# A change to a kernel

A Trainium2 kernel in raw Bass. Each change is traced through the code before it is run; then its result is given, and at the end why.

## The inputs

The reference program's inputs, by name, type and shape:

~~~text
x: float32 [4, 512, 128]
ctx_1024: float32 [4, 77, 128]
L0_xattn_Wq: float32 [128, 128]
L0_xattn_bq: float32 [128]
L0_xattn_Wk: float32 [128, 128]
L0_xattn_bk: float32 [128]
L0_xattn_Wv: float32 [128, 128]
L0_xattn_bv: float32 [128]
L0_xattn_Wo: float32 [128, 128]
L0_xattn_bo: float32 [128]
L0_ffn_w_router: float32 [8, 128]
L0_ffn_Wg: float32 [8, 256, 128]
L0_ffn_Wu: float32 [8, 256, 128]
L0_ffn_Wd: float32 [8, 128, 256]
L0_ffn_sg: float32 [256, 128]
L0_ffn_su: float32 [256, 128]
L0_ffn_sd: float32 [128, 256]
L1_attn_W_qkv: float32 [384, 128]
L1_xattn_ln_media_w: float32 [128]
L1_xattn_ln_media_b: float32 [128]
L1_xattn_ln_lat_w: float32 [128]
L1_xattn_ln_lat_b: float32 [128]
L1_xattn_Wq: float32 [128, 1024]
L1_xattn_bq: float32 [1024]
L1_xattn_Wkv: float32 [128, 2048]
L1_xattn_bkv: float32 [2048]
L1_xattn_Wout: float32 [1024, 128]
L1_xattn_bout: float32 [128]
L1_ffn_cn_w1: float32 [128, 128]
L1_ffn_cn_b1: float32 [128]
L1_ffn_cn_w2: float32 [128, 64]
L1_ffn_cn_b2: float32 [64]
L1_ffn_cn_w3: float32 [64, 32]
L1_ffn_cn_b3: float32 [32]
L1_ffn_cn_w4: float32 [32, 1]
L1_ffn_cn_b4: float32 [1]
L1_ffn_gc_w1: float32 [128, 64]
L1_ffn_gc_b1: float32 [64]
L1_ffn_gc_w2: float32 [64, 32]
L1_ffn_gc_b2: float32 [32]
L1_ffn_gc_w3: float32 [32, 1]
L1_ffn_gc_b3: float32 [1]
L1_ffn_adaptive_range: float32 [1]
~~~

## The kernel

This version passes the check below. Parts that the changes do not touch are left out, as marked.

~~~python
from contextlib import ExitStack
import concourse.bass as bass
from concourse import mybir
F32 = mybir.dt.float32
F32R = mybir.dt.float32r
U32 = mybir.dt.uint32
ACT = mybir.ActivationFunctionType
ALU = mybir.AluOpType
AX = mybir.AxisListType
P = 128
B, S, D = 4, 512, 128
NT = S // P
TILES = B * NT
CK = 77
NH = 16
DH = D // NH
DW = 64
INNER = NH * DW
NHP = NH // 2
PAIRS = B * NHP
KEYS = S + CK
KEYS_PAD = KEYS + 1
KB = (KEYS + P - 1) // P
# ... lines 24 to 33 left out
SCALE_W = DW ** -0.5
# ... lines 35 to 66 left out
def lane_a_tasks():
# ... lines 68 to 71 left out
        for kind, b in between0(tt):
# ... lines 73 to 76 left out
    t += [("qT", 0), ("qT", 1), ("xT", "D", B - 1)] + [("qkv", B - 1, i) for i in range(NT)] + [("qT", 2), ("latT", 0), ("qT", 3)]
    t += [("latT", b) for b in range(1, B)]
# ... lines 79 to 93 left out
        for kind, b in between0(tt):
# ... lines 95 to 102 left out
    for kind, b in (("kv", 0), ("kv", 1), ("oD", 0), ("kv", 2), ("oD", 1), ("oD", 2), ("kv", 3), ("oD", 3)):
# ... lines 104 to 107 left out
                t += [("back", 0), ("back", 1)]
            t += [("twist", c, b)]
    t += [("back", b) for b in range(B - 2, B)]
    return {key: n for n, key in enumerate(t)}
LA, LV = lane_a_tasks(), lane_v_tasks()
SLOTS = 2 * KB
STEPS = PAIRS
MAX_UNITS = {0: [0], 1: [1, 2], 2: [3, 4], 3: [5, 6], 4: [7], 5: [8, 9]}
def step_tasks(p):
    t = {}
    if p + 2 < PAIRS:
        t[0], t[3], t[5] = [("Q", p + 2)], [("K", p + 2)], [("Kt", p + 2)]
# ... lines 120 to 142 stand in the diff
        for slot in range(SLOTS):
            t += step_tasks(p).get(slot, [])
    return {key: n for n, key in enumerate(t + EPILOGUE)}
PJ = proj_tasks()
def decoder(nc, x, ctx, wq0, bq0, wk0, bk0, wv0, bv0, wo0, bo0, w_router, w_g, w_u, w_d, s_g, s_u, s_d, w_qkv,
            med_w, med_b, lat_w, lat_b, wq1, bq1, wkv1, bkv1, wout1, bout1,
            cw1, cb1_, cw2, cb2_, cw3, cb3_, cw4, cb4_, gw1, gb1, gw2, gb2, gw3, gb3, arange, out):
    es = ExitStack()
    with es:
        def sb(name, shape, dt=F32):
            return es.enter_context(nc.sbuf_tensor(name, shape, dt))
        def sem(name):
            return es.enter_context(nc.semaphore(name))
# ... lines 156 to 160 left out
        XT = sb("XT", [P, B, S])
        Y = sb("Y", [P, B, NT, D])
        big_at = nc.sbuf_base
        BIG = sb("BIG", [P, 6656])
# ... lines 165 to 169 left out
        MEDT = sb("MEDT", [P, B, KEYS_PAD - S])
# ... lines 171 to 174 left out
        ident = sb("ident", [P, P])
# ... lines 176 to 215 left out
        kse = sb("kse", [P, B])
        gsum = sb("gsum", [P, B])
        gact1, gact2 = sb("gact1", [64, B]), sb("gact2", [32, B])
        gth = sb("gth", [P, B])
        cA, cB = sb("cA", [P, 1]), sb("cB", [P, B])
        cbias = sb("cbias", [P, 2])
        QA = [[sb(f"QA{r}{h}", [P, S], F32R) for h in range(2)] for r in range(3)]
        KA = [[sb(f"KA{r}{h}", [P, KEYS_PAD], F32R) for h in range(2)] for r in range(3)]
        QB = [[sb(f"QB{r}{h}", [P, S], F32R) for h in range(2)] for r in range(3)]
        KBt = [[sb(f"KB{r}{h}", [P, KEYS_PAD], F32R) for h in range(2)] for r in range(3)]
        mxm = sb("mxm", [P, 2, 2, NT])
# ... lines 227 to 233 stand in the diff
        vflat = VXA[:].rearrange("p a j h d -> p (a j h d)")
        up_weights = vflat[:, 0:2 * NW].rearrange("p (a k d) -> p a k d", a=2, d=P)
        wgT, wuT, wdT = (vflat[:, NW * n:NW * n + NW].rearrange("p (k d) -> p k d", d=P) for n in range(3))
        def over(name, at, shape):
            return nc.alloc_sbuf_tensor_at(name, shape, F32R, offset=at)
        UPHI = over("UPHI", reg_at, [P, 2, EXPERTS * HB, P])
        UPLO = over("UPLO", vxa_at, [P, 2, EXPERTS * HB, P])
        XHI = over("XHI", reg_at + 4 * (6400 - 2 * S), [P, 2, S])
        XLO = over("XLO", xt_at, [P, B, S])
        WQHI, WQLO = over("WQHI", big_at + 4 * 5184, [P, INNER]), over("WQLO", wq1_at, [P, INNER])
        MEDHI, MEDLO = over("MEDHI", big_at + 4 * 6208, [P, B, KEYS_PAD - S]), over("MEDLO", medt_at, [P, B, KEYS_PAD - S])
        WKVHI, WKVLO = over("WKVHI", big_at + 4 * 3072, [P, 2 * INNER]), over("WKVLO", reg_at + 4 * (6400 - 2 * INNER), [P, 2 * INNER])
        LATHI, LATLO = over("LATHI", x_odd_at, [P, B, S]), over("LATLO", xt_at, [P, B, S])
        DG = Y[:].rearrange("p b t d -> p b (t d)")
        RBv = BIG[:, 0:2048].rearrange("p (b n) -> p b n", b=B)
        EX = BIG[:, 2048:6144].rearrange("p (r t n) -> p r t n", r=2, t=NT)
        GX = REG[:, 0:1024].rearrange("p (r n) -> p r n", r=2)
        SM = BIG[:, 0:2 * NH * CK].rearrange("p (r n) -> p r n", r=2)
        PT0 = BIG[0:CK, 2560:2560 + 2 * NH * P].rearrange("p (r h n) -> p r h n", r=2, h=NH)
        QT0 = vflat[:, 3 * NW:3 * NW + 2048].rearrange("p (b n) -> p b n", b=B)
        ctxT, k0T = (vflat[:, 3 * NW + n:3 * NW + n + B * CK].rearrange("p (b k) -> p b k", b=B) for n in (2048, 2048 + B * CK))
        ctxn = vflat[0:CK, 3 * NW + 2048 + 2 * B * CK:3 * NW + 2048 + 2 * B * CK + B * D].rearrange("p (b d) -> p b d", b=B)
        KBD = REG[:, 0:B * NH * CK].rearrange("p (b h k) -> p b h k", b=B, h=NH)
        bv1b = BIG[:, 5120:5120 + NHP * P].rearrange("p (c n) -> p c n", c=NHP)
        C0, C0T = Y, XT
        SG = BIG[:, 0:2048].rearrange("p (r n) -> p r n", r=4)
        HX = BIG[:, 2048:5120].rearrange("p (r k n) -> p r k n", r=3, k=HB)
        QD = X_EVEN[:].rearrange("p (b t) n -> p b t n", b=B)
        KD = Y
        VXv = vflat[:, 3 * NW:3 * NW + B * NT * (D + 1)].rearrange("p (b t n) -> p b t n", b=B, t=NT)
        SQ = vflat[:, 3 * NW + B * NT * (D + 1):3 * NW + B * NT * (D + 1) + 2 * NT * D].rearrange("p (a t n) -> p a t n", a=2, t=NT)
        NSQ = 2 * NT * NH
        sums_at = 3 * NW + B * NT * (D + 1) + 2 * NT * D
        SSQ = [vflat[:, sums_at + NSQ * b:sums_at + NSQ * b + NSQ] for b in range(B - 1)] + [BIG[:, 6520:6520 + NSQ]]
        KVB = BIG[:, 4096:4096 + B * (D + NH)].rearrange("p (b n) -> p b n", b=B)
# ... lines 269 to 275 stand in the diff
        H1 = BIG[:, 0:2048].rearrange("p (b n) -> p b n", b=B)
        H2 = BIG[:, 2048:4096].rearrange("p (b n) -> p b n", b=B)
        H3 = BIG[:, 4096:6144].rearrange("p (b n) -> p b n", b=B)
        TH = REG[:, 0:2048].rearrange("p (b n) -> p b n", b=B)
        CP = REG[:, 2048:4096].rearrange("p (b n) -> p b n", b=B)
        PS = es.enter_context(nc.psum_tensor("PS", [P, 8, 512], F32))
        def bank_a(n):
            return PS[:, 4 + n % 2, :]
        def bank_v(n):
            return PS[:, 6 + n % 2, :]
        x_in = [sem(f"x_in{b}") for b in range(B)]
        ctx_in, w0_in, moe_in, qkv_in, perc_in, cn_in, wkv_in = (sem(n) for n in ("ctx_in", "w0_in", "moe_in", "qkv_in", "perc_in", "cn_in", "wkv_in"))
# ... lines 288 to 294 left out
        wide_hi, wide_lo, lathi_ready, latlo_ready, med_ready = (sem(n) for n in ("wide_hi", "wide_lo", "lathi_ready", "latlo_ready", "med_ready"))
# ... lines 296 to 302 left out
        pj_full, pj_free, hi_ready = (sem(n) for n in ("pj_full", "pj_free", "hi_ready"))
        mu_full, mu_free, cm_ready = (sem(n) for n in ("mu_full", "mu_free", "cm_ready"))
        c_in = [sem(f"c_in{r}") for r in range(3)]
        sw_ready, pw_ready, pv_ready, on_ready = (sem(n) for n in ("sw_ready", "pw_ready", "pv_ready", "on_ready"))
# ... lines 307 to 318 left out
        def _(sp):
# ... lines 320 to 339 left out
            sp.dma_start(b1s[:, 1, :], bkv1[:, 0:NHP]).then_inc(perc_in, 16)
            sp.dma_start(b1s[:, 2, :], bkv1[:, NHP:2 * NHP]).then_inc(perc_in, 16)
# ... lines 342 to 356 left out
            for p in range(PAIRS):
                r = p % 3
                sp.wait_ge(pj_free, PJ["c", p] + 1)
                for h in range(2):
                    row = DW * (1 - h)
# ... lines 362 to 368 left out
        def _(pool):
            pool.memset(ident[:], 0.0).then_inc(consts, 1)
# ... lines 371 to 381 left out
            pool.affine_select(out=ident[:], in_=ident[:], compare_op=ALU.not_equal, fill=1.0, base=0,
# ... lines 383 to 393 left out
            def settled(ins):
                setup[0] += 1
                ins.then_inc(setup_done, 1)
                pool.wait_ge(setup_done, setup[0])
            def last_layers():
                pool.wait_ge(cn_in, N_CN)
                settled(pool.tensor_copy(cn4[0:32, :], w4col[:, 0:1].broadcast_to([32, P])))
                settled(pool.tensor_copy(gn3[:], w4col[:, 1:2].broadcast_to([32, P])))
# ... lines 402 to 410 left out
            settled(pool.tensor_copy(bv0b[:], b0s[:, 2:3].broadcast_to([P, P])))
            for r in range(3):
                for h in range(2):
                    lo = DW * (1 - h)
                    settled(pool.memset(QB[r][h][lo:lo + DW, :].bitcast(F32), 0.0))
                    settled(pool.memset(KBt[r][h][lo:lo + DW, :].bitcast(F32), 0.0))
            for r in range(3):
                for h in range(2):
                    lo = DW * (1 - h)
                    settled(pool.memset(KBt[r][h][lo:lo + 1, :].bitcast(F32), 1.0))
# ... lines 421 to 424 left out
            for b in range(1, B):
                pool.tensor_tensor(KBD[:, b], k0T[:, b, :].unsqueeze(1).broadcast_to([P, NH, CK]),
                                   hmask[:].unsqueeze(2).broadcast_to([P, NH, CK]), ALU.mult).then_inc(kbd_more, 1)
            pool.wait_ge(v_free, LV["cb0",] + 1)
            def residual0(b):
                pool.wait_ge(a_full, LA["xT", "B", b] + 1)
                pool.tensor_tensor(xtile("A", b), xtile("A", b), CB0[:].unsqueeze(1).broadcast_to([P, NT, D]), ALU.add).then_inc(xr_ready, 1)
# ... lines 432 to 437 left out
            def split_w(e):
                pool.wait_ge(uphi_ready, e + 1)
                blocks = slice(HB * e, HB * e + HB)
# ... lines 441 to 459 left out
            def invert(b):
                pool.wait_ge(ssq_ready, b + 1)
                pool.tensor_tensor(SSQ[b], SSQ[b], half_neg[:, 0:1].broadcast_to([P, NSQ]), ALU.pow).then_inc(pow_ready, 1)
# ... lines 463 to 466 left out
                    split_x(b + 2)
                if b < B - 1:
                    invert(b)
                if b == 0:
                    for n in range(3):
                        split_wide(n)
            for key in D_NORMS:
                if key == ("D", 3):
                    split_lat(0)
                    split_wide(3)
                    split_wide(4)
# ... lines 478 to 484 stand in the diff
                    split_lat(1)
            for b in range(2, B):
                split_lat(b)
            pool.wait_ge(v_free, LV["cb1",] + 1)
            for b in range(B):
                pool.wait_ge(x_ready, LN["lat", b] + 1)
                pool.tensor_tensor(xtile("D", b), xtile("D", b), CB1[:].unsqueeze(1).broadcast_to([P, NT, D]), ALU.add).then_inc(xr_ready, 1)
            last_layers()
            for p in range(STEPS):
                if p % NHP == 1 and p > 1:
                    rstd(("E", p // NHP - 1))
# ... lines 496 to 499 left out
        def _(act):
# ... lines 501 to 508 left out
            for b in range(B):
                act.wait_ge(x_in[b], 16)
                for t in range(NT):
                    tt = NT * b + t
                    act.activation(BIG[:, 2048 + 128 * tt:2048 + 128 * tt + 128], XS["0"][:, tt, :], ACT.Square,
# ... lines 514 to 542 left out
            for tt in range(TILES):
# ... lines 544 to 549 left out
                for kind, b in between0(tt):
                    if kind == "cT":
                        evac(("cT", b), C0T[:, b, :])
                    elif kind == "x":
                        input0(b)
                    elif kind == "q":
                        queries0(b)
                    elif kind == "media":
# ... lines 558 to 562 left out
                    elif kind == "xC":
# ... lines 564 to 570 left out
            for e in range(EXPERTS):
                blocks = slice(HB * e, HB * e + HB)
# ... lines 573 to 590 left out
            for n in range(B * EXPERTS * HB):
# ... lines 592 to 594 left out
                act.activation(SG[:, n % 4, :], PS[:, n % 2, :], ACT.Silu).then_inc(silu_ready, 1)
# ... lines 596 to 623 left out
            def latents(b):
                evac(("latT", b), LATT[:, b, :], func=ACT.Identity, scale=lnw[:, 2:3], bias=lnw[:, 3:4])
                act.wait_ge(a_free, LA["latT", b] + 1)
# ... lines 627 to 649 left out
            def hi(key, h):
                kind, p = key
                r, hp = p % 3, p % NHP
                n = PJ[key]
                own, other = slice(DW * h, DW * h + DW), slice(DW * (1 - h), DW * (1 - h) + DW)
                act.wait_ge(pj_full, n + 1)
                if p >= 3 and kind == "Q" and h == 0:
                    act.wait_ge(sw_ready, SLOTS * (p - 2))
                if kind == "Q":
                    dsts, width, bias = (QA[r][h][own, :], QB[r][h][own, :]), S, b1s[own, 0, hp:hp + 1]
                elif kind == "K":
                    dsts, width, bias = (KA[r][h][own, 0:S], KA[r][h][other, 0:S]), S, b1s[own, 1, hp:hp + 1]
                else:
                    dsts, width, bias = (KA[r][h][own, S:KEYS_PAD], KA[r][h][other, S:KEYS_PAD]), KEYS_PAD - S, b1s[own, 1, hp:hp + 1]
                for dst in dsts:
                    act.activation(dst, PS[own, 6 + n % 2, 0:width], ACT.Identity, bias=bias).then_inc(hi_ready, 1)
            for key in PROLOGUE:
                if key[0] in ("Q", "K", "Kt"):
                    for h in range(2):
                        hi(key, h)
                elif key[0] == "latT":
                    latents(key[1])
            for p in range(STEPS):
                tasks = step_tasks(p)
                for slot in range(SLOTS):
                    g = SLOTS * p + slot
                    j = slot % KB
# ... lines 677 to 680 left out
                    act.activation(PX[0:rows, g % 4, :], PS[0:rows, g % 2, :], ACT.Exp, scale=SCALE_W).then_inc(pw_ready, 1)
                    for key, h in splits(tasks, slot):
                        hi(key, h)
            act.wait_ge(on_ready, 2 * PAIRS)
# ... lines 685 to 687 left out
            global_layers = ((gact1[:], 64, ACT.Gelu, 1.0 / S, gnb[0:64, 0:1]), (gact2[:], 32, ACT.Gelu, 1.0, gnb[0:32, 1:2]),
# ... lines 689 to 705 left out
        def _(dve):
            count = [0]
            def link(ins):
                count[0] += 1
                ins.then_inc(dve_seq, 1)
                dve.wait_ge(dve_seq, count[0])
            def norm_stats(key, src, rows=P):
# ... lines 713 to 715 left out
                link(ins)
                for t in range(NT):
                    ins = dve.bn_aggr(out=mv[0:rows, n, t, :], in_=st[0:rows, n % 2, t, :])
                link(ins)
                dve.tensor_scalar_add(ve[0:rows, n, :], mv[0:rows, n, :, 1], LN_EPS).then_inc(var_ready, 1)
            def norm_apply(key, src, dst, rows=P):
                n = LN[key]
                dve.wait_ge(rstd_ready, n + 1)
                for t in range(NT):
                    ins = dve.tensor_scalar(dst[0:rows, t, :], src[0:rows, t, :], mv[0:rows, n, t, 0:1], rs[0:rows, n, t:t + 1],
                                            ALU.subtract, ALU.mult)
# ... lines 727 to 729 left out
            link(dve.tensor_scalar_mul(hmask_s[:], hmask[:], SCALE_N))
            for b in range(B):
                dve.wait_ge(sq_ready, NT * (b + 1))
                cols = slice(NT * b, NT * b + NT)
                dve.tensor_scalar_max(ss[:, cols], ss[:, cols], 1e-37).then_inc(ss_ready, 1)
            for b in range(B):
                dve.wait_ge(rn_ready, b + 1)
                dve.tensor_tensor(DG[:, b, :].rearrange("p (t n) -> p t n", t=NT), ident[:].unsqueeze(1).broadcast_to([P, NT, P]),
                                  rn[:, NT * b:NT * b + NT].unsqueeze(2).broadcast_to([P, NT, P]), ALU.mult).then_inc(diag_ready, 1)
            def sims(b):
                for j in range(NT):
                    n = NT * b + j
                    dve.wait_ge(a_free, LA["rb", b] + 1)
                    link(dve.tensor_scalar(GX[:, n % 2, :], RBv[:, b, :], rn[:, n:n + 1], 1.0 / COS_EPS, ALU.mult, ALU.min))
# ... lines 744 to 747 left out
                    dve.tensor_tensor(EX[:, b % 2, j, :], PS[:, j, :], GX[:, n % 2, :], ALU.mult).then_inc(sim_ready, 1)
            def out_a(b):
                n = LV["oA", b]
                cols = slice(NT * b, NT * b + NT)
                dve.wait_ge(exp_ready, NT * (b + 1))
                link(dve.reciprocal(rinv[:, cols], rsum[:, cols]))
                dve.wait_ge(v_full, n + 1)
                for t in range(NT):
                    ins = dve.scalar_tensor_tensor(Y[:, b, t, :], bank_v(n)[:, P * t:P * t + P], rinv[:, NT * b + t:NT * b + t + 1],
                                                   XS["0"][:, NT * b + t, :], ALU.mult, ALU.add)
                ins.then_inc(v_free, 1)
                dve.wait_ge(v_free, n + 1)
                link(dve.tensor_tensor(Y[:, b], Y[:, b], xtile("0", b), ALU.add))
                norm_stats(("A", b), Y[:, b])
            sims(0)
            def context0():
# ... lines 764 to 768 left out
                dve.tensor_tensor(KBD[:, 0], k0T[:, 0, :].unsqueeze(1).broadcast_to([P, NH, CK]),
                                  hmask[:].unsqueeze(2).broadcast_to([P, NH, CK]), ALU.mult).then_inc(kbd_ready, 1)
# ... lines 771 to 788 left out
            def max_sub(tt):
                r = tt % 2
                dve.wait_ge(s0_ready, tt + 1)
                wide = PS[:, 0:2, 0:6 * CK].rearrange("p a (h k) -> p a h k", k=CK)
                rest = PS[:, 2, 0:4 * CK].rearrange("p (h k) -> p h k", k=CK)
                dve.tensor_reduce(mx0[:, r, 0:12].rearrange("p (a h) -> p a h", a=2), wide, AX.X, ALU.max)
                link(dve.tensor_reduce(mx0[:, r, 12:16], rest, AX.X, ALU.max))
# ... lines 796 to 799 left out
                dve.tensor_tensor(sm[:, 0:12, :].rearrange("p (a h) k -> p a h k", a=2), wide,
                                  mx0[:, r, 0:12].rearrange("p (a h) -> p a h", a=2).unsqueeze(3).broadcast_to([P, 2, 6, CK]), ALU.subtract)
                dve.tensor_tensor(sm[:, 12:16, :], rest, mx0[:, r, 12:16].unsqueeze(2).broadcast_to([P, 4, CK]),
# ... lines 803 to 810 left out
            def divide0(tt):
                b, t = divmod(tt, NT)
                dve.wait_ge(pv0_full, tt + 1)
                o = PS[:, 3, 0:NH * (DH + 1)].rearrange("p (h d) -> p h d", h=NH)
                link(dve.reciprocal(r0[:, tt % 2, :], o[:, :, DH]))
                dve.tensor_tensor(C0[:, b, t, :].rearrange("p (h d) -> p h d", h=NH), o[:, :, 0:DH],
                                  r0[:, tt % 2, :].unsqueeze(2).broadcast_to([P, NH, DH]), ALU.mult).then_inc(pv0_free, 1)
            def route(b):
# ... lines 819 to 824 left out
                link(ins)
# ... lines 826 to 828 left out
                link(ins)
                link(dve.tensor_copy(topf[:, b], topi[:, b, :, 0:2]))
            def combine(b):
                dve.wait_ge(etop_ready, b + 1)
                link(dve.tensor_scalar_add(wtop[:, b, 0, :], etop[:, b, :], 1.0))
                link(dve.reciprocal(wtop[:, b, 0, :], wtop[:, b, 0, :]))
                dve.tensor_tensor(wtop[:, b, 1, :], etop[:, b, :], wtop[:, b, 0, :], ALU.mult)
                for i in range(2):
                    ins = dve.tensor_tensor(eq[:, i], iota[:].unsqueeze(1).broadcast_to([P, NT, E]),
                                            topf[:, b, :, i].unsqueeze(2).broadcast_to([P, NT, E]), ALU.is_equal)
                link(ins)
                for i in range(2):
                    ins = dve.tensor_tensor(eq[:, i], eq[:, i], wtop[:, b, i, :].unsqueeze(2).broadcast_to([P, NT, E]), ALU.mult)
                link(ins)
                link(dve.tensor_tensor(comb[:, b], eq[:, 0], eq[:, 1], ALU.add))
            max_sub(0)
            for tt in range(TILES):
# ... lines 846 to 856 left out
                    norm_apply(("B", tt // NT - 1), Y[:, tt // NT - 1], xtile("B", tt // NT - 1))
                for kind, b in between0(tt):
                    if kind == "y":
                        y_b(b)
                    elif kind == "route":
# ... lines 862 to 866 left out
            def gate(n):
# ... lines 868 to 872 left out
                dve.tensor_tensor(HX[:, e_all % 3, k, :], PS[:, 2 + n % 2, :], SG[:, n % 4, :], ALU.mult).then_inc(h_ready, 1)
            def sum_squares(b):
                dve.wait_ge(sqq_ready, 2 * b + 2)
                link(dve.tensor_reduce(SSQ[b], SQ.rearrange("p a t (h d) -> p (a t h) d", d=DH), AX.X, ALU.add))
                dve.tensor_scalar_max(SSQ[b], SSQ[b], L2_EPS ** 2).then_inc(ssq_ready, 1)
            def scale_qk(b):
# ... lines 879 to 882 left out
                for a, x in enumerate((QD, KD)):
                    x = x[:, b].rearrange("p t (h d) -> p (t h) d", d=DH)
                    ins = dve.tensor_tensor(x, x, SSQ[b][:, NT * NH * a:NT * NH * (a + 1)].unsqueeze(2).broadcast_to([P, NT * NH, DH]), ALU.mult)
                ins.then_inc(qkn_ready, 1)
            def accumulate(e_all):
# ... lines 888 to 892 left out
                else:
                    for t in range(NT):
                        ins = dve.scalar_tensor_tensor(Y[:, b, t, :], bank_v(n)[:, P * t:P * t + P], comb[:, b, t, e:e + 1],
                                                       XS["B"][:, NT * b + t, :] if e == 0 else Y[:, b, t, :], ALU.mult, ALU.add)
# ... lines 897 to 907 left out
            for e_all in range(B * EXPERTS):
# ... lines 909 to 916 left out
                if e_all == 0:
                    norm_apply(("B", B - 1), Y[:, B - 1], xtile("B", B - 1))
                    combine(B - 2)
                    dve.wait_ge(perc_in, N_PERC)
                    dve.tensor_copy(bv1b, b1s[:, 2, :].unsqueeze(2).broadcast_to([P, NHP, P])).then_inc(bv1_ready, 1)
# ... lines 922 to 928 left out
            def gather_kv(b):
# ... lines 930 to 932 left out
                dve.tensor_tensor(KVB[:, b, 0:D].rearrange("p (h d) -> p h d", h=NH), kv[:, 0:D].rearrange("p (h d) -> p h d", h=NH),
                                  hmask_s[:].unsqueeze(2).broadcast_to([P, NH, DH]), ALU.mult)
# ... lines 935 to 937 left out
            def out_d(b):
                for h in range(2):
# ... lines 940 to 943 left out
                    link(dve.reciprocal(rec, o[:, :, D:D + NH]))
                    for t in range(2):
                        ins = dve.tensor_tensor(Y[:, b, 2 * h + t, :].rearrange("p (h d) -> p h d", h=NH),
                                                o[:, t, 0:D].rearrange("p (h d) -> p h d", h=NH),
                                                rec[:, t, :].unsqueeze(2).broadcast_to([P, NH, DH]), ALU.mult)
                    ins.then_inc(v_free, 1)
                    dve.wait_ge(v_free, n + 1)
                link(dve.tensor_tensor(Y[:, b], Y[:, b], xtile("C", b), ALU.add))
# ... lines 952 to 980 left out
            def norm_left(i):
                if i == 0:
                    apply_d(("lat", 1))
                elif i == 1:
                    norm_stats(("lat", 2), xtile("D", 2))
                elif i == 2:
                    apply_d(("D", 3))
                elif i == 3:
                    dve.wait_ge(x_ready, LN["D", 3] + 1)
                    norm_stats(("lat", 3), xtile("D", 3))
                elif i == 4:
# ... lines 992 to 994 left out
            def lo(key, h):
                kind, p = key
                r, hp = p % 3, p % NHP
                n = PJ[key]
                dve.wait_ge(hi_ready, 12 * p + {"Q": 0, "K": 4, "Kt": 8}[kind] + 2 * h + 2)
                rows, other = slice(DW * h, DW * h + DW), slice(DW * (1 - h), DW * (1 - h) + DW)
                if kind == "Q":
                    lead, dst, width, bias = QA[r][h][rows, :], QA[r][h][other, :], S, b1s[rows, 0, hp:hp + 1]
                elif kind == "K":
                    lead, dst, width, bias = KA[r][h][rows, 0:S], KBt[r][h][rows, 0:S], S, b1s[rows, 1, hp:hp + 1]
                else:
                    width = KEYS_PAD - S
                    lead, dst, bias = KA[r][h][rows, S:KEYS_PAD], KBt[r][h][rows, S:KEYS_PAD], b1s[rows, 1, hp:hp + 1]
                ins = dve.scalar_tensor_tensor(dst, PS[rows, 6 + n % 2, 0:width], bias, lead.bitcast(F32), ALU.add, ALU.subtract)
                if h == 1:
                    ins.then_inc(pj_free, 1)
            def value(key):
                _, b, u = key
                n = PJ[key]
                j, half = divmod(u, 2)
                rows = min(P, KEYS - P * j)
# ... lines 1016 to 1023 stand in the diff
                dve.wait_ge(pj_full, n + 1)
                if p >= 2:
                    dve.wait_ge(c_in[(p - 2) % 3], 32 * ((p - 2) // 3 + 1))
                dve.tensor_scalar_mul(crow[:, p % 2, :], PS[0:2 * NT, 6 + n % 2, 0:P], -1.0).then_inc(pj_free, 1)
            def task(key):
                kind = key[0]
                n = PJ[key]
                if kind == "V":
# ... lines 1032 to 1040 stand in the diff
                    dve.wait_ge(xr_ready, B + b + 1)
                    dve.tensor_tensor(Y[:, b], PS[:, 6 + n % 2, :].rearrange("p (t d) -> p t d", t=NT), xtile("D", b), ALU.add).then_inc(pj_free, 1)
            def maxima(p, u):
                h, m = divmod(u, 5)
                g = 10 * p + u
                dve.wait_ge(mu_full, g + 1)
                if m < NT:
                    dve.tensor_reduce(mxm[:, p % 2, h, m:m + 1], PS[:, 2 + g % 2, :], AX.X, ALU.max).then_inc(mu_free, 1)
                else:
                    dve.tensor_reduce(mxt[:, p % 2, h, :], PS[:, 2 + g % 2, 0:NT * (KEYS_PAD - S)].rearrange("p (t k) -> p t k", t=NT),
                                      AX.X, ALU.max).then_inc(mu_free, 1)
                    dve.wait_ge(mu_free, g + 1)
                    dve.tensor_tensor(cmx[:, p % 2, h, :], mxm[:, p % 2, h, :], mxt[:, p % 2, h, :], ALU.max).then_inc(cm_ready, 1)
# ... lines 1054 to 1066 stand in the diff
                elif key[0] == "norm":
                    norm_left(key[1])
                elif key[0] == "latT":
                    continue
                elif key[0] in ("Q", "K", "Kt"):
                    for h in range(2):
                        lo(key, h)
                else:
                    task(key)
            for p in range(STEPS):
                tasks = step_tasks(p)
                for slot in range(SLOTS):
                    if p + 1 < PAIRS:
                        for u in MAX_UNITS.get(slot, []):
                            maxima(p + 1, u)
                    if slot == 0 and p:
                        head_out(2 * p - 1)
                    if slot == KB:
                        head_out(2 * p)
                    for key, h in splits(tasks, slot - 1):
                        lo(key, h)
                    if p % NHP == 1 and p > 1:
                        b = p // NHP - 1
                        if slot == 7:
                            dve.wait_ge(pj_free, PJ["yE", b] + 1)
                            norm_stats(("E", b), Y[:, b])
                        elif slot == 8:
                            norm_apply(("E", b), Y[:, b], xtile("E", b))
                    for key in tasks.get(slot, []):
# ... lines 1096 to 1107 stand in the diff
            for b in range(B):
                dve.wait_ge(a_free, LA["xT", "F", b] + 1)
                dve.tensor_reduce(gsum[:, b:b + 1], FS[:, b, :], AX.X, ALU.add).then_inc(gs_ready, 1)
            dve.wait_ge(a_free, LA["gn", 2] + 1)
            link(dve.tensor_scalar(cB[:], gth[:], ar1[:], 0.7, ALU.mult, ALU.mult))
            link(dve.tensor_scalar_add(cB[:], cB[:], 0.1))
            def back(b):
                n = LV["back", b]
                dve.wait_ge(v_full, n + 1)
                dve.tensor_tensor(Y[:, b], bank_v(n).rearrange("p (t d) -> p t d", t=NT), xtile("E", b), ALU.add).then_inc(v_free, 1)
                dve.wait_ge(v_free, n + 1)
                norm_stats(("F", b), Y[:, b])
                if b:
                    norm_apply(("F", b - 1), Y[:, b - 1], xtile("0", b - 1))
            for c in range(CYCLES):
                for b in range(B):
# ... lines 1124 to 1127 left out
                    link(dve.tensor_scalar(CP[:, b, :], TH[:, b, :], cA[:], cB[:, b:b + 1], ALU.mult, ALU.add))
                    n = LV["twist", c, b]
                    dve.wait_ge(v_full, n + 1)
                    dve.tensor_tensor(CP[:, b, :], CP[:, b, :], bank_v(n), ALU.mult).then_inc(v_free, 1)
# ... lines 1132 to 1137 left out
        def _(pe):
# ... lines 1139 to 1148 left out
            def mm(dst, lhsT, rhs, start=True, stop=True, **kw):
                return pe.matmul(dst, lhsT, rhs, start=start, stop=stop, **kw)
            def product(dst, a_hi, a_lo, b_hi, b_lo):
                mm(dst, a_hi, b_hi, stop=False)
                mm(dst, a_hi, b_lo, start=False, stop=False)
                return mm(dst, a_lo, b_hi, start=False)
            def transposes(srcs, rows=P):
                def emit(bank):
                    for n, src in enumerate(srcs):
                        ins = pe.transpose(bank[0:src.shape[1], rows * n:rows * n + rows], src, ident[0:rows, 0:rows])
# ... lines 1159 to 1166 left out
            def dots(b):
                pe.wait_ge(diag_ready, b + 1)
                lane_a(("rb", b), lambda bank: mm(bank, ones[:], DG[:, b, :]))
                pe.wait_ge(a_free, LA["xT", "A", b] + 1)
                for j in range(NT):
                    if b:
                        pe.wait_ge(sim_ready, NT * (b - 1) + j + 1)
                    mm(PS[:, j, :], XT[:, b, P * j:P * j + P], XT[:, b, :]).then_inc(dots_ready, 1)
            def out_a(b):
                pe.wait_ge(exp_ready, NT * (b + 1))
                def emit(bank):
                    for i in range(NT):
                        for j in range(NT):
                            ins = mm(bank[:, P * i:P * i + P], EX[:, b % 2, j, P * i:P * i + P], XS["0"][:, NT * b + j, :],
# ... lines 1181 to 1183 left out
            def context0():
# ... lines 1185 to 1188 left out
                lane_v(("k0",), lambda bank: mm(bank[:, 0:B * CK], wk0s[:], ctxT[:].rearrange("p b k -> p (b k)")))
                def v0(bank):
                    for b in range(B):
                        ins = mm(bank[0:CK, D * b:D * b + D], ctxT[:, b, :], wv0s[:])
# ... lines 1193 to 1195 left out
                lane_v(("cb0",), lambda bank: mm(bank[:, 0:D], bv0b[:], wo0s[:]))
# ... lines 1197 to 1206 left out
            def queries0(b):
                pe.wait_ge(a_free, LA["xT", "B", b] + 1)
                lane_a(("qT0", b), lambda bank: mm(bank, wq0s[:], XT[:, b, :]))
# ... lines 1210 to 1212 left out
            def route(b):
                pe.wait_ge(a_free, LA["xT", "C", b] + 1)
                pe.wait_ge(qkv_in, N_QKV)
                def router(bank):
                    for t in range(NT):
                        ins = mm(bank[:, E * t:E * t + E], XT[:, b, P * t:P * t + P], wrT[:])
                    return ins
                lane_v(("router", b), router)
            def scores0(tt):
# ... lines 1222 to 1229 left out
                for n, (h0, hn) in enumerate(((0, 6), (6, 6), (12, 4))):
                    ins = mm(PS[:, n, 0:hn * CK], QT0[:, b, P * t:P * t + P], KBD[:, b, h0:h0 + hn, :].rearrange("p h k -> p (h k)"))
# ... lines 1232 to 1238 left out
            def weigh0(tt):
# ... lines 1240 to 1244 left out
                for h in range(NH):
                    ins = mm(PS[:, 3, (DH + 1) * h:(DH + 1) * (h + 1)], PT0[:, tt % 2, h, :], v0x[:, b, h, :])
# ... lines 1247 to 1250 left out
            def y_b(b):
                pe.wait_ge(a_free, LA["cT", b] + 1)
                def emit(bank):
                    for t in range(NT):
                        ins = mm(bank[:, P * t:P * t + P], C0T[:, b, P * t:P * t + P], wo0s[:])
# ... lines 1256 to 1260 left out
            for tt in range(TILES):
# ... lines 1262 to 1266 left out
                for kind, b in between0(tt):
                    if kind == "cT":
                        c_t(b)
                    elif kind == "x":
                        input0(b)
                    elif kind == "q":
                        queries0(b)
                    elif kind == "y":
                        y_b(b)
                    elif kind == "media":
                        pe.wait_ge(x_ready, LN["media", 0] + 1)
                        lane_a(("mediaT",), transposes([ctxn[:, b, :] for b in range(B)], rows=CK))
                    elif kind == "xC":
                        input_c(b)
                    elif kind == "route":
# ... lines 1282 to 1286 left out
            def up(e_all):
# ... lines 1288 to 1293 left out
                for k in range(HB):
# ... lines 1295 to 1297 left out
                    product(PS[:, n % 2, :], UPHI[:, 0, HB * e + k, :], UPLO[:, 0, HB * e + k, :], *parts).then_inc(g_ready, 1)
                    if n >= 2:
                        pe.wait_ge(h_ready, n - 1)
                    product(PS[:, 2 + n % 2, :], UPHI[:, 1, HB * e + k, :], UPLO[:, 1, HB * e + k, :], *parts).then_inc(u_ready, 1)
            def down(e_all):
                b, e = divmod(e_all, EXPERTS)
                pe.wait_ge(h_ready, HB * (e_all + 1))
                def emit(bank):
                    for t in range(NT):
                        for k in range(HB):
                            ins = mm(bank[:, P * t:P * t + P], HX[:, e_all % 3, k, P * t:P * t + P], wdT[:, HB * e + k, :],
# ... lines 1309 to 1311 left out
            def bias_row():
                pe.wait_ge(bv1_ready, 1)
                pe.wait_ge(perc_in, N_PERC)
                def emit(bank):
                    for c in range(NHP):
                        ins = mm(bank[:, 0:D], bv1b[:, c, :], wout1s[:, c, :], start=c == 0, stop=c == NHP - 1)
# ... lines 1318 to 1322 left out
            def qkv(b):
                pe.wait_ge(a_free, LA["xT", "D", b] + 1)
                pe.wait_ge(vx_ones, 1)
                for t in range(NT):
                    lane_a(("qkv", b, t), lambda bank: mm(bank[:, 0:3 * D], XT[:, b, P * t:P * t + P], wqkvT[:].rearrange("p k n -> p (k n)")))
# ... lines 1328 to 1344 left out
            def keys_values(b):
                pe.wait_ge(sp_ready, b + 1)
                lane_a(("qT", b), transposes([QD[:, b, t, :] for t in range(NT)]))
                def kv(bank):
                    for t in range(NT):
                        ins = mm(bank[:, 0:D + 1], KD[:, b, t, :], VXv[:, b, t, :], start=t == 0, stop=t == NT - 1)
                    return ins
                lane_v(("kv", b), kv)
            def latents(b):
                pe.wait_ge(x_ready, LN["lat", b] + 1)
                lane_a(("latT", b), transposes(tiles_of(LAT[:, b])))
            def output_d(b):
                pe.wait_ge(a_free, LA["qT", b] + 1)
                pe.wait_ge(kvb_ready, b + 1)
                for h in range(2):
                    def emit(bank):
                        for t in range(2):
                            tt = 2 * h + t
                            ins = mm(bank[:, (D + NH) * t:(D + NH) * (t + 1)], QTD[:, b, P * tt:P * tt + P], KVB[:, b, :])
# ... lines 1364 to 1379 left out
            def s_wide(p, slot):
                g = SLOTS * p + slot
                h, j = divmod(slot, KB)
                r, rows = p % 3, min(P, KEYS - P * j)
                if g == 0:
                    pe.wait_ge(setup_done, N_E_OPERANDS)
                    pe.wait_ge(a_free, LA["latT", B - 1] + 1)
                if slot == 0:
                    pe.wait_ge(c_in[r], 32 * (p // 3 + 1))
                if g >= 2:
                    pe.wait_ge(pw_ready, g - 1)
                dst = PS[0:rows, g % 2, :]
                mm(dst, KA[r][h][:, P * j:P * j + rows], QA[r][h][:], stop=False)
                mm(dst, KBt[r][h][:, P * j:P * j + rows], QB[r][h][:], start=False).then_inc(sw_ready, 1)
            def pv(g):
                p, slot = divmod(g, SLOTS)
                h, j = divmod(slot, KB)
                b, hp = divmod(p, NHP)
                head = 2 * p + h
                rows = min(P, KEYS - P * j)
# ... lines 1400 to 1410 stand in the diff
                g, r = 10 * p + u, p % 3
                if u == 0:
                    pe.wait_ge(hi_ready, 12 * (p + 1))
                    pe.wait_ge(pj_free, PJ["Kt", p] + 1)
                if g >= 2:
                    pe.wait_ge(mu_free, g - 1)
                if m < NT:
                    mm(PS[:, 2 + g % 2, :], QA[r][h][:, P * m:P * m + P], KA[r][h][:, 0:S]).then_inc(mu_full, 1)
                else:
                    w = KEYS_PAD - S
                    for t in range(NT):
                        ins = mm(PS[:, 2 + g % 2, w * t:w * t + w], QA[r][h][:, P * t:P * t + P], KA[r][h][:, S:KEYS_PAD])
                    ins.then_inc(mu_full, 1)
            def task(key):
                n = PJ[key]
                if n >= 2:
                    pe.wait_ge(pj_free, n - 1)
                bank = PS[:, 6 + n % 2, :]
                kind = key[0]
                if kind in ("Q", "K", "Kt"):
                    b, hp = divmod(key[1], NHP)
                    pe.wait_ge(latlo_ready, b + 1)
                    cols = slice(P * hp, P * hp + P)
                    if kind == "Q":
                        ins = product(bank, WQHI[:, cols], WQLO[:, cols], LATHI[:, b, :], LATLO[:, b, :])
                    elif kind == "K":
                        ins = product(bank, WKVHI[:, cols], WKVLO[:, cols], LATHI[:, b, :], LATLO[:, b, :])
                    else:
                        ins = product(bank[:, 0:KEYS_PAD - S], WKVHI[:, cols], WKVLO[:, cols], MEDHI[:, b, :], MEDLO[:, b, :])
                elif kind == "V":
                    _, b, u = key
                    pe.wait_ge(latlo_ready, b + 1)
                    pe.wait_ge(wide_lo, 7)
                    j, half = divmod(u, 2)
                    cols = slice(INNER + 512 * half, INNER + 512 * half + 512)
                    rows = min(P, KEYS - P * j)
                    hi, lo = (LATHI[:, b, P * j:P * j + P], LATLO[:, b, P * j:P * j + P]) if j < NT else (MEDHI[:, b, 0:CK], MEDLO[:, b, 0:CK])
                    ins = product(bank[0:rows, :], hi, lo, WKVHI[:, cols], WKVLO[:, cols])
                elif kind == "c":
# ... lines 1450 to 1463 stand in the diff
                ins.then_inc(pj_full, 1)
            for key in PROLOGUE:
                if key[0] == "max":
                    max_unit(0, key[1])
                elif key[0] == "norm":
                    continue
                elif key[0] == "latT":
                    latents(key[1])
                else:
                    task(key)
            for p in range(STEPS):
                tasks = step_tasks(p)
                for slot in range(SLOTS):
                    s_wide(p, slot)
                    if p + 1 < PAIRS:
                        for u in MAX_UNITS.get(slot, []):
                            max_unit(p + 1, u)
                    if SLOTS * p + slot:
                        pv(SLOTS * p + slot - 1)
# ... lines 1483 to 1496 stand in the diff
            def back(b):
                pe.wait_ge(state_ready, B * (CYCLES - 1) + b + 1)
                lane_v(("back", b), transposes([FS[:, b, P * t:P * t + P] for t in range(NT)]))
            layers = ((cn1, FS), (cn2, H1), (cn3, H2), (cn4, H3))
            for c, group, layer in [(c, group, layer) for c in range(CYCLES) for group in coupling_groups(c) for layer in range(4)]:
                w, src = layers[layer]
                if c == 0 and layer == 3:
                    pe.wait_ge(pj_free, len(PJ))
                for b in group:
                    if (c, layer, b) == LAST_INPUT:
                        input_f(b)
                        pe.wait_ge(a_free, LA["xT", "F", b] + 1)
                    elif c == 0 and layer == 0:
# ... lines 1510 to 1514 left out
                    lane_a(("cn", c, layer, b), lambda bank: mm(bank, w[:], src[:, b, :]))
                    if layer == 3:
                        lane_v(("twist", c, b), lambda bank: mm(bank, twist[:], FS[:, b, :]))
                if c == 0 and layer < 3:
# ... lines 1519 to 1523 left out
                    lane_a(("gn", layer), lambda bank: mm(bank[0:rows, 0:B], gw[:], gsrc[:]))
# ... lines 1525 to 1535 left out
def kernel(**inputs):
# ... lines 1537 to 1557 left out
    args.append(nc.dram_tensor("out", (B, S, D), F32, kind="ExternalOutput").ap())
# ... lines 1559 to 1561 left out
~~~

## The check

Each version is built for the chip and then run in the instruction-level simulator with its race detector on. The run must end, and the outputs must be finite and agree with the reference within bounds. A version can fail by a data race, a semaphore race, a deadlock, NaN or inf, wrong values, a read of memory that it has not written, or a refusal by the build. The simulator fills memory that was never written with NaN and refuses most reads of bytes that still belong to an earlier tile. The race detector takes semaphore waits and drains, with what follows from them, as order. Queue order serves between TensorE's matmuls and transposes, except in the row-tile case below; on another engine it does not order a compute instruction's write after an earlier compute instruction's read, whatever the distance. It also counts as data races, when nothing orders them, two engines on one PSUM bank and 32-partition quadrant, reads included; two matmuls from different row tiles of one tiling mode into one bank and quadrant; and two Pool instructions in which different Q7 cores both read or both write the same 16 partitions, the cores being counted from each operand's start partition. A wait on an engine's compute instruction covers its earlier compute instructions. Most reads of SBUF or PSUM bytes last written under another tensor's name are refused, padding included.

## Change 1, to the kernel above

~~~diff
--- before.py
+++ after.py
@@ -120,23 +120,23 @@
     if p + 1 < PAIRS:
         t[6] = [("c", p + 1)]
     b, hp = divmod(p, NHP)
-    if b + 1 < B and hp < KB:
-        t[2] = [("V", b + 1, 2 * hp)]
-        t[7] = [("V", b + 1, 2 * hp + 1)]
-    if p:
-        t[8] = [("oT", p - 1)]
+    half, step = 1 - hp // 4, hp % 4
+    owner = b + 1 - half
+    for slot, j in ((2, 2 * step), (7, 2 * step + 1)):
+        if owner < B and j < KB:
+            t[slot] = [("V", owner, 2 * j + half)]
     if b and hp == 0:
-        t[9] = [("yE", b - 1)]
+        t[2] = t[2] + [("yE", b - 1)]
     return t
 def splits(tasks, slot):
     now = [(key, 0) for key in tasks.get(slot, []) if key[0] in ("Q", "K", "Kt")]
     return ([(key, 1) for key in tasks.get(slot - 1, []) if key[0] in ("Q", "K")] + now
             + [(key, 1) for key, _ in now if key[0] == "Kt"])
-PROLOGUE = ([("norm", 0), ("Q", 0), ("K", 0), ("Kt", 0), ("latT", 1), ("norm", 1), ("norm", 2), ("V", 0, 0), ("V", 0, 1),
-             ("max", 0), ("max", 1), ("norm", 3), ("V", 0, 2), ("max", 2), ("max", 3), ("norm", 4), ("V", 0, 3), ("max", 4),
-             ("max", 5), ("norm", 5), ("latT", 2), ("V", 0, 4), ("max", 6), ("max", 7), ("V", 0, 5), ("max", 8),
-             ("max", 9), ("c", 0), ("Q", 1), ("V", 0, 6), ("K", 1), ("latT", 3), ("V", 0, 7), ("Kt", 1), ("V", 0, 8), ("V", 0, 9)])
-EPILOGUE = [("oT", PAIRS - 1), ("yE", B - 1)]
+PROLOGUE = ([("norm", 0), ("Q", 0), ("K", 0), ("Kt", 0), ("latT", 1), ("norm", 1), ("norm", 2), ("V", 0, 0),
+             ("max", 0), ("max", 1), ("norm", 3), ("V", 0, 2), ("max", 2), ("max", 3), ("norm", 4), ("max", 4),
+             ("max", 5), ("norm", 5), ("latT", 2), ("V", 0, 4), ("max", 6), ("max", 7), ("max", 8),
+             ("max", 9), ("c", 0), ("Q", 1), ("V", 0, 6), ("K", 1), ("latT", 3), ("Kt", 1), ("V", 0, 8)])
+EPILOGUE = [("yE", B - 1)]
 def proj_tasks():
     t = [key for key in PROLOGUE if key[0] not in ("max", "norm", "latT")]
     for p in range(STEPS):
@@ -227,7 +227,6 @@
         mxt = sb("mxt", [P, 2, 2, NT])
         cmx = sb("cmx", [P, 2, 2, NT])
         crow = sb("crow", [2 * NT, 2, P])
-        rden = sb("rden", [P, 2, NT])
         vxa_at = nc.sbuf_base
         VXA = sb("VXA", [P, 2, KB, NH, DW + 1])
         NW = HB * EXPERTS * D
@@ -269,7 +268,9 @@
         QTD = XT
         LAT, LATT = Y, XT
         PX = BIG[:, 0:2048].rearrange("p (r n) -> p r n", r=4)
-        CT = BIG[:, 2048:2048 + 2 * NT * P].rearrange("p (r t n) -> p r t n", r=2, t=NT)
+        rden = BIG[:, 2048:2048 + S]
+        VV = vflat[:, 0:KB * NHP * 3 * DW].rearrange("p (j c d) -> p j c d", j=KB, c=NHP)
+        VH = vflat[:, 0:KB * NHP * 3 * DW].rearrange("p (j c h d) -> p j c h d", j=KB, c=NHP, h=3)
         OT = REG[:, 0:NHP * S].rearrange("p (c n) -> p c n", c=NHP)
         wkv1s = REG[:, 6400 - 2 * INNER:6400]
         FS = XT
@@ -478,7 +479,7 @@
                 rstd(key)
                 if key == ("D", 3):
                     pool.wait_ge(v_full, LV["kv", B - 1] + 1)
-                    settled(pool.memset(VXA[:, :, :, :, DW:DW + 1], 1.0))
+                    settled(pool.memset(VV[:, :, :, DW:2 * DW], 1.0))
                     split_wide(5)
                     split_wide(6)
                 elif key == ("lat", 2):
@@ -1016,8 +1017,8 @@
                 if b == 0 and u == 0:
                     dve.wait_ge(setup_done, N_E_OPERANDS)
                 dve.wait_ge(pj_full, n + 1)
-                dve.tensor_copy(VXA[0:rows, b % 2, j, 8 * half:8 * half + 8, 0:DW],
-                                PS[0:rows, 6 + n % 2, :].rearrange("p (h d) -> p h d", h=8)).then_inc(pj_free, 1)
+                dve.tensor_copy(VH[0:rows, j, 4 * half:4 * half + 4, 0:3:2, :],
+                                PS[0:rows, 6 + n % 2, :].rearrange("p (c h d) -> p c h d", c=4, h=2)).then_inc(pj_free, 1)
             def c_rows(key):
                 p = key[1]
                 n = PJ[key]
@@ -1032,9 +1033,6 @@
                     value(key)
                 elif kind == "c":
                     c_rows(key)
-                elif kind == "oT":
-                    dve.wait_ge(pj_full, n + 1)
-                    dve.tensor_copy(OT[:, key[1] % NHP, :], PS[:, 6 + n % 2, :]).then_inc(pj_free, 1)
                 else:
                     b = key[1]
                     dve.wait_ge(pj_full, n + 1)
@@ -1054,13 +1052,12 @@
             def head_out(head):
                 p, h = divmod(head, 2)
                 b = p // NHP
-                o = PS[:, 4 + head % 2, 0:NT * (DW + 1)].rearrange("p (t d) -> p t d", t=NT)
+                own, other = slice(DW * h, DW * h + DW), slice(DW * (1 - h), DW * (1 - h) + DW)
                 dve.wait_ge(pv_ready, KB * (head + 1))
-                link(dve.reciprocal(rden[:, head % 2, :], o[:, :, DW]))
-                if p >= 2:
-                    dve.wait_ge(pj_full, PJ["oT", p - 2] + 1)
-                dve.tensor_tensor(CT[:, p % 2, :, DW * h:DW * h + DW], o[:, :, 0:DW],
-                                  rden[:, head % 2, :].unsqueeze(2).broadcast_to([P, NT, DW]), ALU.mult).then_inc(on_ready, 1)
+                link(dve.reciprocal(rden[own, :], PS[other, 4 + h, :]))
+                if h == 0 and p and p % NHP == 0:
+                    dve.wait_ge(pj_full, PJ["yE", b - 1] + 1)
+                dve.tensor_tensor(OT[own, p % NHP, :], PS[own, 4 + h, :], rden[own, :], ALU.mult).then_inc(on_ready, 1)
             for key in PROLOGUE:
                 if key[0] == "max":
                     maxima(0, key[1])
@@ -1096,12 +1093,11 @@
                         if key[0] not in ("Q", "K", "Kt"):
                             task(key)
             head_out(2 * PAIRS - 1)
-            task(EPILOGUE[0])
             dve.wait_ge(cn_in, N_CN)
             dve.tensor_scalar_mul(cbias[:, 0:1], cnb[:, 3:4], 0.5)
             dve.tensor_scalar_mul(cA[:], ar1[:], 0.3)
             dve.tensor_scalar_mul(cbias[:, 1:2], gnb[:, 2:3], 0.5).then_inc(coef_ready, 1)
-            task(EPILOGUE[1])
+            task(EPILOGUE[0])
             dve.wait_ge(pj_free, PJ["yE", B - 1] + 1)
             norm_stats(("E", B - 1), Y[:, B - 1])
             norm_apply(("E", B - 1), Y[:, B - 1], xtile("E", B - 1))
@@ -1400,11 +1396,10 @@
                 pe.wait_ge(pw_ready, g + 1)
                 if j == 0 and head >= 2:
                     pe.wait_ge(on_ready, head - 1)
-                if j == 0 and hp == 0 and h == 0:
-                    pe.wait_ge(pj_free, PJ["V", b, 2 * KB - 1] + 1)
-                for t in range(NT):
-                    ins = mm(PS[:, 4 + head % 2, (DW + 1) * t:(DW + 1) * (t + 1)], PX[0:rows, g % 4, P * t:P * t + P],
-                             VXA[0:rows, b % 2, j, 2 * hp + h, :], start=j == 0 and t == 0, stop=j == KB - 1, skip_group_check=True)
+                if j == 0 and hp % 4 == 0 and h == 0:
+                    pe.wait_ge(pj_free, PJ["V", b, 2 * (KB - 1) + hp // 4] + 1)
+                at = DW * h
+                ins = mm(PS[:, 4 + h, :], VV[0:rows, j, hp, at:at + 2 * DW], PX[0:rows, g % 4, :], start=j == 0, stop=j == KB - 1)
                 ins.then_inc(pv_ready, 1)
             def max_unit(p, u):
                 h, m = divmod(u, 5)
@@ -1450,14 +1445,9 @@
                     p = key[1]
                     pe.wait_ge(cm_ready, 2 * (p + 1))
                     ins = pe.transpose(bank[0:2 * NT, 0:P], cmx[:, p % 2].rearrange("p h t -> p (h t)"), ident[:])
-                elif kind == "oT":
-                    p = key[1]
-                    pe.wait_ge(on_ready, 2 * (p + 1))
-                    for t in range(NT):
-                        ins = pe.transpose(bank[:, P * t:P * t + P], CT[:, p % 2, t, :], ident[:])
                 else:
                     b = key[1]
-                    pe.wait_ge(pj_free, PJ["oT", NHP * b + NHP - 1] + 1)
+                    pe.wait_ge(on_ready, 2 * NHP * (b + 1))
                     for t in range(NT):
                         for c in range(NHP):
                             ins = mm(bank[:, P * t:P * t + P], OT[:, c, P * t:P * t + P], wout1s[:, c, :], start=c == 0, stop=c == NHP - 1)
@@ -1483,14 +1473,13 @@
                     for key in tasks.get(slot, []):
                         task(key)
             pv(SLOTS * STEPS - 1)
-            task(EPILOGUE[0])
             def input_f(b):
                 pe.wait_ge(x_ready, LN["E", b] + 1)
                 lane_a(("xT", "F", b), transposes(tiles_of(xtile("E", b))))
             pe.wait_ge(on_ready, 2 * PAIRS)
             for b in range(B - 1):
                 input_f(b)
-            task(EPILOGUE[1])
+            task(EPILOGUE[0])
             pe.wait_ge(cn_in, N_CN)
             pe.wait_ge(setup_done, N_POOL)
             global_layers = ((gn1, gsum, 64), (gn2, gact1, 32), (gn3, gact2, P))
~~~

### Trace

1. Hunks in the diff's order.
 - `step_tasks`: V tasks are rescheduled by `half, step`. The `oT` task goes, and `yE` moves from slot 9 to slot 2. `PROLOGUE` keeps only even V units; `EPILOGUE` is `yE` alone.
 - The `rden` tensor is removed (32 bytes per partition). `CT` goes; `rden` becomes BIG 2048:2560; `VV`/`VH` are views of VXA.
 - The Pool memset now fills `VV[:, :, :, DW:2 * DW]`.
 - `value` writes `VH`. The `oT` copy on VectorE goes.
 - `head_out` reads PSUM banks 4+h and writes `OT` directly.
 - Epilogue on VectorE: one task fewer.
 - `pv`: one matmul per block into `PS[:, 4 + h, :]`, with a new V wait.
 - PE `oT` goes; `yE` waits on `on_ready`. PE epilogue: one task fewer.

2. Constants: KEYS = 589, KB = 5 (last block 77 rows), SLOTS = 10, NHP = 8, PAIRS = 32.

3. V schedule. For hp 0..3, half = 1 and owner = b; for hp 4..7, half = 0 and owner = b+1. Step 0 gives j = 0, 1; step 1 gives 2, 3; step 2 gives 4 only; step 3 nothing. Units 1,3,5,7,9 of b run in its hp 0..2, and units 0,2,..,8 of b+1 in hp 4..6. The prologue holds 0,2,4,6,8 of b = 0. Every unit appears once. `t[2] = t[2] + ...` at hp 0: owner = b < B and j = 0, so `t[2]` exists and no KeyError arises.

4. Are V values ready when `pv` reads them? At hp 0, `pv` waits for `PJ["V", b, 8]`; at hp 4, for `PJ["V", b, 9]`. These are j = 4 of the right half, the last of their five. `pj_free` comes from VectorE in task order, so the earlier four are covered. At p = 0 the unit is the prologue's last entry, which VectorE reaches before step 0. Closed.

5. VV is now a single buffer: can V of b+1 overwrite a half in use? Unit 0 of b+1 is written at hp 4, slot 2, into c 0..3. The last read of c 3 is `pv` for hp 3 slot 9, issued at PE slot 0 of hp 4. The V product is issued after it, and `value` waits `dve.wait_ge(pj_full, n + 1)`. A wait on a PE instruction covers its earlier ones, so the reads are done. Unit 1 of b at hp 0 slot 2 likewise follows hp 7's last `pv`, issued at slot 0. Closed.

6. Layout. VV has 5·8·192 = 7680 elements, inside VXA's 2·5·16·65 = 10400. Each pair is [v0 | ones | v1]. For h = 0 columns 0:128 give values on partitions 0..63 and the sum on 64..127; for h = 1 columns 64:192 give the sum on 0..63 and values on 64..127. `own` and `other` match. `value` maps 512 columns as (c 4, h 2, d 64) to h indices 0 and 2 by `0:3:2`, which is head order 8·half + 2c + h. Rows 0:77 for j = 4 are written and read alike. All bytes read are written under VXA: ones by the memset, values by `value`.

7. Does denser writing in 0..7680 hit older contents? `wgT`, `wuT`, `wdT`, UPLO and perhaps VXv lie there. The memset waits `v_full` of `("kv", B - 1)`; PE's `down` and `kv` reads precede that. SQ and SSQ feed the scaled Q and K that `kv` needs through `sp_ready`. `value` writes follow a `pj_full` later on PE, and unit 0 also waits `setup_done`. One `settled` memset replaces one, so the counts hold. The constant N_E_OPERANDS is left out, but the memset's place in the count is unchanged. Closed.

8. The `pv` matmul: lhsT [rows, 128], moving [rows, 512], both F32; output is [128, 512] fp32, exactly one 2 KiB bank, the PSUM page's limit in the Trainium skill. `start=j == 0` begins the group; j = 1..4 add. Banks 4 and 5 hold one head each. Head ≥ 2 waits `on_ready` ≥ head-1, so head-2's reads of that bank have ended. Heads 0 and 1 follow lane A's use of banks 4 and 5, closed by `pe.wait_ge(a_free, LA["latT", B - 1] + 1)` at g = 0. Later `input_f` uses lane A after `on_ready` ≥ 64. Neither bank is shared by two engines without a wait between them.

9. `head_out` operands: reciprocal reads PSUM partitions `other` and writes SBUF partitions `own`, both starting at 0 or 64; 64 lanes. The multiply has one PSUM input and one SBUF input, which the PSUM page's one-PSUM-input rule allows. `link` orders the read of `rden`. Does head+2 overwrite `rden[own, :]` while head's multiply reads it? Head's `on_ready` gates `pv` of head+2, and VectorE waits for that `pv_ready`. Closed.

10. `rden` at BIG 2048:2560 lies between PX (0:2048) and WKVHI (from 3072). It is within the old CT range, and its first write also follows `pv_ready`. H2 later takes 2048:4096; ACT first waits `on_ready` ≥ 2·PAIRS. Writer and reader both use the name BIG. Closed.

11. `OT` is written from step 0, earlier than before. REG 0:4096 held UPHI and KBD, read by PE before; the write follows `pv_ready`. WKVLO starts at 4352. For b ≥ 1, hp 0, h 0 the write waits `pj_full` of `("yE", b - 1)`, so PE has finished reading `OT`; later pairs follow that wait. `yE` b waits `on_ready` ≥ 16(b+1), all heads of b, both partition halves and all eight c. RAW and WAR are closed.

12. Deadlock around `yE` at p = 8. VectorE slot 0 runs `head_out(15)`, needing `pv` 79, issued at PE slot 0. PE slot 2 issues s_wide, max units 3 and 4, `pv`, V (index n), then `yE` (n+1). `yE` needs `on_ready` 16 and `pj_free` ≥ n, meaning Q(10) done. VectorE slot 2 takes maxima 3, 4 first (already issued by PE), then `lo(Q, 1)`, whose `hi` ACT ran at slot 1, then V, then `yE`. No step needs a later PE instruction. `head_out(16)` at slot 5 waits for `yE`, issued at slot 2.

13. Increment order of `pj_free`: VectorE does Q (h 1 at slot 2), V, `yE`, K (slot 5), Kt (slot 6), c (slot 6), V (slot 7). PJ lists the same order, so counts name the right tasks. `norm_stats(("E", b))` at slot 7 of hp 1 follows `yE`.

14. Prologue with fewer V: all `norm`, `latT`, `max`, c and Q/K/Kt entries keep their relative order; c 0 still follows max 9, which gives `cm_ready` 2. PE's wait `pj_free` ≥ n-1 concerns a task two earlier, already reached by VectorE. Closed.

15. Epilogue: PE waits `on_ready` 64 after the last `pv`; VectorE gives it in `head_out(63)`. `input_f(0..2)` depend on E norms from hp 1 of b = 1..3. `yE` 3 then runs on PE, and VectorE takes it as `EPILOGUE[0]`. The later `pe.wait_ge(pj_free, len(PJ))` counts the shortened list. TH and CP overwrite REG after PE work queued behind `yE` 3. No printed line still uses "oT" or `CT`.

16. Weighing: no fault was found. The riskiest new access is the overwrite of the single-buffered VV half, closed by `dve.wait_ge(pj_full, n + 1)` on a V product queued behind the last `pv` reading that half. The remaining doubt lies in left-out lines and the strided `0:3:2` slice. The forecast is a pass.

Verdict before the run: it passes the check (chance of passing: 88 in 100).

### Result

The version passed the check. It also gave the right result on a Trainium2 chip.

## Why change 1 passed

A near version failed with a data race:

~~~text
PsumBankConflict: PSUM bank conflict (core 0): PE WRITE(PS) and the earlier Activation READ(PS) both use PSUM bank 6, partitions 64-95, and nothing orders them: the earlier instruction is Activation instruction #506 and engine PE is only synchronized with Activation instructions through #504.
Prior Instruction I-1506 : ACT Activation out=[dt.float32r@KA11_set:[[590, 64], [1, 512]]] in=[dt.float32@PS_set+265216:[[4096, 64], [1, 512]], dt.float32@b1s_set+1546:[[24, 64], [1, 1]], 1, 0] func=ActivationFunctionType.Identity  update:S[hi_ready]++1
[cut]
~~~

From that version to this one:

~~~diff
--- before.py
+++ after.py
@@ -127,5 +127,5 @@
             t[slot] = [("V", owner, 2 * j + half)]
     if b and hp == 0:
-        t[4] = [("yE", b - 1)]
+        t[2] = t[2] + [("yE", b - 1)]
     return t
 def splits(tasks, slot):
~~~

The place most likely to break is the count on `pj_free`. PE reuses a projection bank after `pe.wait_ge(pj_free, n - 1)`, which assumes that VectorE increments in `PJ` order. `t[2] = t[2] + [("yE", b - 1)]` keeps that order. At slot 2 VectorE runs `lo` for Q's second half, then V, then `yE`; K, issued by PE at slot 3, is freed at slot 5.

In the near version `yE` stood at slot 4, between K (PE slot 3) and Kt (PE slot 5). VectorE frees K only at slot 5, because it uses `splits(tasks, slot - 1)`, but it ran `yE` at slot 4. If K has index n, Kt has n + 2 and waits for n + 1. The increment of `yE` supplied that value while K's second half was still being read.

Kt shares K's bank. The message names an Activation read of bank 6 from partition 64 into `KA11`, width 512: K with r = 1, h = 1, which fits p + 2 = 10 at p = 8. The PE write is likely Kt's, and #504 likely the Exp that `pv` awaits through `pw_ready`.

The rule comes from the code's counting; the message shows the conflict.

The trace in hindsight. Step 13 decided it: it compared VectorE's increment order with `PJ` and found Q, V, `yE`, K, Kt, c, V in both, exactly what the near version lacked. Step 12 supports it with the wait of `yE` on Q(10). Step 16 ranked the single `VV` buffer as riskiest; the near run shows that the place of `yE` was at least as delicate. 

Steps 7 and 10 rest partly on left-out lines: the extent of `NW`, the setup count and ACT's later writes to BIG. The pass settles the doubts about the `0:3:2` slice and those lines for the simulator; the chip run also gave the right result.

To carry over. When a task moves in a schedule whose buffers are freed by one counting semaphore, list the consumer's increments, with its own slot delay, against the producer's order. A task that is freed ahead of an earlier one lets a count release the wrong bank.
